# Two stacked cross-attention layers over sixteen batches in hand-synchronised Bass, software-pipelined across five engines

A Trainium2 kernel in raw Bass, reviewed for correctness before it was run.

## The reference

~~~python
import numpy as np
import jax
import jax.numpy as jnp
def _softmax(x, axis=-1):
    return jax.nn.softmax(x, axis=axis)
def _gelu(x):
    return jax.nn.gelu(x, approximate=True)
def _silu(x):
    return jax.nn.silu(x)
def _sigmoid(x):
    return jax.nn.sigmoid(x)
def _layernorm(x, axis=-1, eps=1e-05):
    m = jnp.mean(x, axis=axis, keepdims=True)
    v = jnp.var(x, axis=axis, keepdims=True)
    return (x - m) / jnp.sqrt(v + eps)
def _scatter_add(tgt, idx, src, axis=0):
    return tgt.at[idx].add(src)
def _segment_sum(src, seg, n):
    return jax.ops.segment_sum(src, seg, n)
kernel_name = 'mk_xattn_seq_d2_seqx_r4_d86a6b'
def setup_inputs(seed: int=0):
    np.random.seed(seed)
    _w = jnp.asarray
    def _rec_inputs():
        import jax
        import jax.numpy as jnp
        _rk = jax.random.key(seed)
        x = -0.0003929 + 0.9999 * jax.random.normal(jax.random.fold_in(_rk, 1), (16, 512, 256), jnp.float32)
        _lenS = 512 - jax.random.randint(jax.random.fold_in(_rk, 7), (16,), 0, max(1, 512 // 4) + 1, jnp.int32)
        _lenS2 = 64 - jax.random.randint(jax.random.fold_in(_rk, 8), (16,), 0, max(1, 64 // 4) + 1, jnp.int32)
        _ctx_1024P = jax.random.normal(jax.random.fold_in(_rk, 11), (16, 16, 256), jnp.float32)
        _ctx_1024c = jax.random.dirichlet(jax.random.fold_in(_rk, 511), 0.3 * jnp.ones((16,), jnp.float32), (16, 64))
        _ctx_1024t = jnp.einsum('bsk,bkd->bsd', _ctx_1024c, _ctx_1024P)
        _ctx_1024t = _ctx_1024t * jax.lax.rsqrt(jnp.mean(jnp.square(_ctx_1024t)) + 1e-12) * 0.953939
        ctx_1024 = 0.000227908 + 0.99994 * (_ctx_1024t + 0.3 * jax.random.normal(jax.random.fold_in(_rk, 611), (16, 64, 256), jnp.float32))
        itok_BxS_0_255 = jax.random.randint(jax.random.fold_in(_rk, 12), (16, 512), 0, 64, jnp.int32)
        return (x, ctx_1024, itok_BxS_0_255)
    x, ctx_1024, itok_BxS_0_255 = _rec_inputs()
    def _L0_xattn_setup():
        import jax, jax.numpy as jnp
        import numpy as np
        import math
        EPS_RMS = 1.1920929e-07
        EPS_DEN = 1e-06
        def rmsnorm(x, gamma):
            ms = jnp.mean(x * x, axis=-1, keepdims=True)
            return x * jax.lax.rsqrt(ms + EPS_RMS) * gamma
        key = jax.random.key(seed)
        ks = jax.random.split(key, 8)
        B, T, K, D = (4, 1024, 64, 256)
        x_tokens = jax.random.normal(ks[0], (B, T, D), dtype=jnp.float32)
        ctx = jax.random.normal(ks[1], (B, K, D), dtype=jnp.float32)
        idx = jnp.sort(jax.random.randint(ks[2], (B, T), 0, K), axis=-1)
        s = 1.0 / math.sqrt(D)
        Wq = jax.random.normal(ks[3], (D, D), dtype=jnp.float32) * s
        Wk = jax.random.normal(ks[4], (D, D), dtype=jnp.float32) * s
        Wv = jax.random.normal(ks[5], (D, D), dtype=jnp.float32) * s
        Wo = jax.random.normal(ks[6], (D, D), dtype=jnp.float32) * s
        return {'x_tokens': x_tokens, 'ctx': ctx, 'ctx_index_per_token': idx, 'gamma_q': jnp.ones((D,), jnp.float32), 'gamma_kv': jnp.ones((D,), jnp.float32), 'Wq': Wq, 'Wk': Wk, 'Wv': Wv, 'Wo': Wo}
    _L0_xattn_all = _L0_xattn_setup()
    _L0_xattn_in = {k: v for k, v in _L0_xattn_all.items() if k in ('gamma_q', 'gamma_kv', 'Wq', 'Wk', 'Wv', 'Wo')}
    del _L0_xattn_all
    def _L1_xattn_setup():
        import jax, jax.numpy as jnp
        import numpy as np
        D_MODEL = 256
        PROJ = 256
        LN_EPS = 1e-05
        key = jax.random.key(seed)
        ks = jax.random.split(key, 12)
        B, Q, N = (16, 16, 1024)
        s = 1.0 / np.sqrt(D_MODEL)
        sp = 1.0 / np.sqrt(PROJ)
        return {'virtual_node': jax.random.normal(ks[0], (B, Q, D_MODEL), jnp.float32), 'node_features': jax.random.normal(ks[1], (B, N, D_MODEL), jnp.float32), 'Wq': jax.random.uniform(ks[2], (D_MODEL, PROJ), jnp.float32, -s, s), 'bq': jax.random.uniform(ks[3], (PROJ,), jnp.float32, -s, s), 'Wk': jax.random.uniform(ks[4], (D_MODEL, PROJ), jnp.float32, -s, s), 'bk': jax.random.uniform(ks[5], (PROJ,), jnp.float32, -s, s), 'Wv': jax.random.uniform(ks[6], (D_MODEL, PROJ), jnp.float32, -s, s), 'bv': jax.random.uniform(ks[7], (PROJ,), jnp.float32, -s, s), 'Wf': jax.random.uniform(ks[8], (PROJ, D_MODEL), jnp.float32, -sp, sp), 'bf': jax.random.uniform(ks[9], (D_MODEL,), jnp.float32, -sp, sp), 'ln_gamma': jnp.ones((D_MODEL,), jnp.float32), 'ln_beta': jnp.zeros((D_MODEL,), jnp.float32)}
    _L1_xattn_all = _L1_xattn_setup()
    _L1_xattn_in = {k: v for k, v in _L1_xattn_all.items() if k in ('Wq', 'bq', 'Wk', 'bk', 'Wv', 'bv', 'Wf', 'bf', 'ln_gamma', 'ln_beta')}
    del _L1_xattn_all
    return {'x': x, 'ctx_1024': ctx_1024, 'itok_BxS_0_255': itok_BxS_0_255, 'L0_xattn_gamma_q': _L0_xattn_in['gamma_q'], 'L0_xattn_gamma_kv': _L0_xattn_in['gamma_kv'], 'L0_xattn_Wq': _L0_xattn_in['Wq'], 'L0_xattn_Wk': _L0_xattn_in['Wk'], 'L0_xattn_Wv': _L0_xattn_in['Wv'], 'L0_xattn_Wo': _L0_xattn_in['Wo'], 'L1_xattn_Wq': _L1_xattn_in['Wq'], 'L1_xattn_bq': _L1_xattn_in['bq'], 'L1_xattn_Wk': _L1_xattn_in['Wk'], 'L1_xattn_bk': _L1_xattn_in['bk'], 'L1_xattn_Wv': _L1_xattn_in['Wv'], 'L1_xattn_bv': _L1_xattn_in['bv'], 'L1_xattn_Wf': _L1_xattn_in['Wf'], 'L1_xattn_bf': _L1_xattn_in['bf'], 'L1_xattn_ln_gamma': _L1_xattn_in['ln_gamma'], 'L1_xattn_ln_beta': _L1_xattn_in['ln_beta']}
def reference(x, ctx_1024, itok_BxS_0_255, L0_xattn_gamma_q, L0_xattn_gamma_kv, L0_xattn_Wq, L0_xattn_Wk, L0_xattn_Wv, L0_xattn_Wo, L1_xattn_Wq, L1_xattn_bq, L1_xattn_Wk, L1_xattn_bk, L1_xattn_Wv, L1_xattn_bv, L1_xattn_Wf, L1_xattn_bf, L1_xattn_ln_gamma, L1_xattn_ln_beta):
    import jax
    import jax.numpy as jnp
    def _L0_xattn_ref(x_tokens, ctx, ctx_index_per_token, gamma_q, gamma_kv, Wq, Wk, Wv, Wo):
        import jax, jax.numpy as jnp
        import numpy as np
        import math
        EPS_RMS = 1.1920929e-07
        EPS_DEN = 1e-06
        def rmsnorm(x, gamma):
            ms = jnp.mean(x * x, axis=-1, keepdims=True)
            return x * jax.lax.rsqrt(ms + EPS_RMS) * gamma
        B, T, D = x_tokens.shape
        K = ctx.shape[1]
        H = 16
        hd = D // H
        def split(x):
            return x.reshape(B, -1, H, hd).transpose(0, 2, 1, 3)
        q = split(rmsnorm(x_tokens, gamma_q) @ Wq.T)
        kn = rmsnorm(ctx, gamma_kv)
        k = split(kn @ Wk.T)
        v = split(kn @ Wv.T)
        ctx_pos = jnp.arange(K)[None, None, :]
        mask = (jnp.abs(ctx_pos - ctx_index_per_token[:, :, None]) <= 1)[:, None]
        scores = jnp.einsum('bhqd,bhkd->bhqk', q, k) / math.sqrt(hd)
        w = jnp.square(jax.nn.relu(scores))
        w = jnp.where(mask, w, 0.0)
        denom = jnp.maximum(w.sum(-1, keepdims=True), EPS_DEN)
        out = jnp.einsum('bhqk,bhkd->bhqd', w / denom, v)
        out = out.transpose(0, 2, 1, 3).reshape(B, T, D)
        return x_tokens + out @ Wo.T
    def _L1_xattn_ref(virtual_node, node_features, Wq, bq, Wk, bk, Wv, bv, Wf, bf, ln_gamma, ln_beta):
        import jax, jax.numpy as jnp
        import numpy as np
        D_MODEL = 256
        PROJ = 256
        LN_EPS = 1e-05
        gelu = lambda x: jax.nn.gelu(x, approximate=False)
        q = gelu(jnp.einsum('bqd,dp->bqp', virtual_node, Wq) + bq)
        k = gelu(jnp.einsum('bnd,dp->bnp', node_features, Wk) + bk)
        v = gelu(jnp.einsum('bnd,dp->bnp', node_features, Wv) + bv)
        scores = jnp.einsum('bqp,bnp->bqn', q, k)
        w = jax.nn.softmax(scores, axis=-1)
        attended = jnp.einsum('bqn,bnp->bqp', w, v)
        out = jnp.einsum('bqp,pd->bqd', attended, Wf) + bf
        x = out + virtual_node
        mu = jnp.mean(x, axis=-1, keepdims=True)
        var = jnp.mean(jnp.square(x - mu), axis=-1, keepdims=True)
        return (x - mu) * jax.lax.rsqrt(var + LN_EPS) * ln_gamma + ln_beta
    x = _L0_xattn_ref(x, ctx_1024, itok_BxS_0_255, L0_xattn_gamma_q, L0_xattn_gamma_kv, L0_xattn_Wq, L0_xattn_Wk, L0_xattn_Wv, L0_xattn_Wo)
    x = _L1_xattn_ref(x, ctx_1024, L1_xattn_Wq, L1_xattn_bq, L1_xattn_Wk, L1_xattn_bk, L1_xattn_Wv, L1_xattn_bv, L1_xattn_Wf, L1_xattn_bf, L1_xattn_ln_gamma, L1_xattn_ln_beta)
    return x
_drawn_inputs = setup_inputs
def setup_inputs(seed=0):
    import zlib
    import numpy as np
    out = dict(_drawn_inputs(seed))
    spreads = {'L0_xattn_gamma_q': (1.0, 0.2),
     'L0_xattn_gamma_kv': (1.0, 0.2),
     'L1_xattn_ln_gamma': (1.0, 0.2),
     'L1_xattn_ln_beta': (0.0, 0.1)}
    factors = {'L1_xattn_bq': 8.0, 'L1_xattn_bk': 8.0, 'L1_xattn_bv': 6.521}
    for name, (base, spread) in spreads.items():
        noise = np.random.default_rng([zlib.crc32(name.encode()), seed]).standard_normal(out[name].shape)
        drawn = base * np.exp(spread * noise) if base else spread * noise
        out[name] = jnp.asarray(drawn.astype(out[name].dtype))
    for name, factor in factors.items():
        out[name] = (out[name] * factor).astype(out[name].dtype)
    return out
~~~

## The kernel

A first version; none has passed the check yet.

The kernel fuses a local-window squared-ReLU cross-attention layer with a softmax cross-attention and layer-norm layer. Context keys and values for all sixteen batches are prepared once, with the RMS gammas folded into the weights and the output projection folded into the second layer's values. Each step then runs layer one of batch `f` beside layer two of batch `f - 1`, with explicit semaphores between the engines. To fit SBUF, the prologue's weights and contexts borrow parts of `xT_all`, `w` and `q1T_zT` that are filled with their own data only later.

~~~python
import concourse.bass as bass
from concourse import mybir
from contextlib import ExitStack
B, T, D, K, H = 16, 512, 256, 64, 16
HD = D // H
P = 128
DC = D // P
TT = T // P
PAIRS = H // 2
HPH = H // DC
EPS_RMS = 1.1920929e-07
EPS_DEN = 1e-06
LN_EPS = 1e-05
CT = B * K // P
C_ID, C_HEAD, C_HALF, C_DEN, C_POS, C_END = 0, 128, 136, 138, 234, 236
def xattn_pair(nc: bass.Bass, xT, ctx, ctxT, idx, gq, gkv, wq0T, wk0T, wv0T, wo0T,
               wq1, bq1, wk1, bk1, wv1, bv1, wf1, bf1, ln_g, ln_b, consts, out):
    f32 = mybir.dt.float32
    i32 = mybir.dt.int32
    ALU = mybir.AluOpType
    ACT = mybir.ActivationFunctionType
    AX = mybir.AxisListType
    es = ExitStack()
    with es:
        def sb(name, shape, dt=f32):
            return es.enter_context(nc.sbuf_tensor(name, shape, dt))
        def sem(name):
            return es.enter_context(nc.semaphore(name))
        cst = sb("cst", [P, C_END])
        ident = cst[:, C_ID:C_ID + P]
        head_mask = cst[:, C_HEAD:C_HEAD + HPH]
        half_mask = cst[:, C_HALF:C_HALF + 2]
        den_sel = cst[:, C_DEN:C_DEN + 96].rearrange("p (s c) -> p s c", s=3)
        pos = cst[:, C_POS:C_POS + 1]
        pos1 = cst[:, C_POS + 1:C_POS + 2]
        wts = {n: sb("w_" + n, [P, DC, D]) for n in ("q0", "o0", "q1")}
        vec = sb("vec", [P, 5, DC])
        bf_row = sb("bf_row", [P, D])
        lng_row = sb("lng_row", [P, D])
        lnb_row = sb("lnb_row", [P, D])
        minus_half = sb("minus_half", [P, CT])
        ln_eps = sb("ln_eps", [P, TT])
        xT_all = sb("xT_all", [P, B, DC, T])
        k0T = sb("k0T", [P, DC, B * K])
        v0d = sb("v0d", [P, B, D])
        k1T = sb("k1T", [P, DC, B * K + K])
        vfd = sb("vfd", [P, B, D])
        kblk = sb("kblk", [P, DC, HPH * K])
        vblk = sb("vblk", [P, PAIRS, 2 * HD])
        vf = sb("vf", [P, D])
        idx_sb = sb("idx_sb", [P, T], i32)
        above = sb("above", [P, T])
        mask = sb("mask", [P, T])
        q0T = sb("q0T", [P, DC, T])
        xsq = sb("xsq", [P, DC, T])
        w = sb("w", [P, PAIRS, T])
        den_sb = sb("den_sb", [P, T])
        dmin = sb("dmin", [P, TT])
        dcl = sb("dcl", [P, TT, H])
        rden = sb("rden", [P, TT, H])
        rexp = sb("rexp", [P, TT, D])
        rep_sb = sb("rep_sb", [P, DC, T])
        oT_xpT = sb("oT_xpT", [P, 2, DC, T])
        oT, xpT = oT_xpT[:, 0, :, :], oT_xpT[:, 1, :, :]
        q1T_zT = sb("q1T_zT", [P, 2, DC, T])
        q1T, zT = q1T_zT[:, 0, :, :], q1T_zT[:, 1, :, :]
        smax = sb("smax", [P, TT])
        sdiff = sb("sdiff", [P, TT, K])
        ex = sb("ex", [P, TT, K])
        ssum = sb("ssum", [P, TT])
        rsum = sb("rsum", [P, TT])
        en = sb("en", [P, TT, 2 * K])
        eT = sb("eT", [P, T])
        stats = sb("stats", [P, TT, 6])
        mean_gap, nmean2, m2_sum, gap_sq, var = (sb(n, [P, TT]) for n in ("mean_gap", "nmean2", "m2_sum", "gap_sq", "var"))
        veps = sb("veps", [P, TT])
        rstd = sb("rstd", [P, TT])
        nmean = sb("nmean", [P, TT])
        nbias = sb("nbias", [P, TT])
        zn_zo = sb("zn_zo", [P, 2, TT, D])
        zn, zo = zn_zo[:, 0, :, :], zn_zo[:, 1, :, :]
        ctx_sb = w[:, 0:4, :].rearrange("p a b -> p (a b)").rearrange("p (t d) -> p t d", d=D)
        kn = w[:, 4:8, :].rearrange("p a b -> p (a b)").rearrange("p (t d) -> p t d", d=D)
        ctxT_sb = q1T_zT[:, :, :, :].rearrange("p a b c -> p a (b c)")
        for n, name in enumerate(("k0", "v0", "k1", "v1")):
            wts[name] = xT_all[:, B // 2 - 2 + n // 2, n % 2, :].rearrange("p (c d) -> p c d", c=DC)
        wts["f1"] = xT_all[:, B // 2 - 3, 0, :].rearrange("p (c d) -> p c d", c=DC)
        knT = xT_all[:, B // 2:B // 2 + 4, :, :].rearrange("p a b c -> p (a b c)").rearrange("p (c b j k) -> p c b j k", c=DC, j=2, k=K)
        v1T = xT_all[:, B // 2 + 4:, :, :].rearrange("p a b c -> p (a b c)").rearrange("p (c b j k) -> p c b j k", c=DC, j=2, k=K)
        csq = xsq[:, 0, 0:D]
        cms = sb("cms", [P, CT])
        cmean = sb("cmean", [P, CT])
        crs = sb("crs", [P, CT])
        ps = es.enter_context(nc.psum_tensor("ps", [P, 8, 512], f32))
        consts_in, ctx_in, w0_in, w1_in, x_in, idx_in = map(sem, (
            "consts_in", "ctx_in", "w0_in", "w1_in", "x_in", "idx_in"))
        folded, cms_done, cmean_done, crs_done, kn_done, knT_mm, knT_cp, ev_mm, ev_cp, half_set = map(sem, (
            "folded", "cms_done", "cmean_done", "crs_done", "kn_done", "knT_mm", "knT_cp", "ev_mm", "ev_cp",
            "half_set"))
        en_zero = sem("en_zero")
        kblk_ready, vblk_ready, vf_ready = map(sem, ("kblk_ready", "vblk_ready", "vf_ready"))
        above_ready, mask_ready, xsq_ready = map(sem, ("above_ready", "mask_ready", "xsq_ready"))
        q0_mm, q0_ready, s_mm, relu_done, w_ready = map(sem, ("q0_mm", "q0_ready", "s_mm", "relu_done", "w_ready"))
        den_mm, num_mm, den_cp, denT_mm, dmin_ready, dcl_ready, rden_ready = map(sem, (
            "den_mm", "num_mm", "den_cp", "denT_mm", "dmin_ready", "dcl_ready", "rden_ready"))
        rexp_ready, rep_mm, rep_cp, o_ready = map(sem, ("rexp_ready", "rep_mm", "rep_cp", "o_ready"))
        xp_mm, xp_ready, q1_mm, q1_ready, sc_mm = map(sem, ("xp_mm", "xp_ready", "q1_mm", "q1_ready", "sc_mm"))
        smax_ready, sdiff_ready, ex_ready, ssum_ready, rsum_ready, en_ready = map(sem, (
            "smax_ready", "sdiff_ready", "ex_ready", "ssum_ready", "rsum_ready", "en_ready"))
        eT_mm, eT_ready, att_mm, z_ready, zt_mm = map(sem, ("eT_mm", "eT_ready", "att_mm", "z_ready", "zt_mm"))
        stats_ready, parts_ready, gap_ready, var_ready, veps_ready, rstd_ready, nmean_ready, nbias_ready = map(sem, (
            "stats_ready", "parts_ready", "gap_ready", "var_ready", "veps_ready", "rstd_ready", "nmean_ready", "nbias_ready"))
        zn_ready, zg_ready, zo_ready, out_done = map(sem, ("zn_ready", "zg_ready", "zo_ready", "out_done"))
        block = es.enter_context(nc.Block())
        FIRST_STEADY, LAST_STEADY = 2, B - 1
        def steps(engine, step):
            step(0, None)
            step(1, 0)
            with engine.Fori(FIRST_STEADY, LAST_STEADY) as i:
                step(i, i - 1)
            step(B - 1, B - 2, last=True)
            step(None, B - 1)
        def after(n):
            return n + 1
        @block.sync
        def _(sp):
            sp.dma_start(cst[:, :], consts).then_inc(consts_in, 16)
            sp.dma_start(ctx_sb, ctx.rearrange("(t p) d -> p t d", p=P)).then_inc(ctx_in, 16)
            for i, v in enumerate((gq, gkv, bq1, bk1, bv1)):
                sp.dma_start(vec[:, i, :], v).then_inc(consts_in, 16)
            for n, v in (("k0", wk0T), ("v0", wv0T), ("q0", wq0T), ("o0", wo0T)):
                sp.dma_start(wts[n][:, :, :], v.rearrange("(c p) e -> p c e", p=P)).then_inc(w0_in, 16)
            sp.dma_start(ctxT_sb[:, :, :], ctxT.rearrange("(c p) n -> p c n", p=P)).then_inc(w1_in, 16)
            for n, v in (("k1", wk1), ("v1", wv1), ("f1", wf1), ("q1", wq1)):
                sp.dma_start(wts[n][:, :, :], v.rearrange("(c p) e -> p c e", p=P)).then_inc(w1_in, 16)
            for t, v in ((bf_row, bf1), (lng_row, ln_g), (lnb_row, ln_b)):
                sp.dma_start(t[:, :], v.partition_broadcast(P)).then_inc(w1_in, 16)
            def load(i):
                sp.dma_start(xT_all[:, i, :, :], xT[i].rearrange("(c p) t -> p c t", p=P)).then_inc(x_in, 16)
                sp.dma_start(idx_sb[:, :], idx[i].partition_broadcast(P)).then_inc(idx_in, 16)
            load(0)
            with sp.Fori(1, B) as i:
                sp.wait_ge(x_in, 16 * i)
                sp.wait_ge(mask_ready, i)
                load(i)
        @block.gpsimd
        def _(pool):
            nc.gpsimd.memset(minus_half[:, :], -0.5).then_inc(half_set, 1)
            nc.gpsimd.memset(ln_eps[:, :], LN_EPS).then_inc(half_set, 1)
            nc.gpsimd.memset(en[:, :, :], 0.0).then_inc(en_zero, 1)
            nc.gpsimd.memset(k1T[:, :, B * K:], 0.0).then_inc(en_zero, 1)
            pool.wait_ge(cms_done, CT)
            nc.gpsimd.tensor_scalar(cmean[:, :], cms[:, :], 1.0 / D, EPS_RMS, ALU.mult, ALU.add).then_inc(cmean_done, 1)
            pool.wait_ge(cmean_done, 1)
            pool.wait_ge(half_set, 2)
            nc.gpsimd.tensor_tensor(crs[:, :], cmean[:, :], minus_half[:, :], ALU.pow).then_inc(crs_done, 1)
            def build_kblk(f):
                for g in range(DC):
                    last = nc.gpsimd.tensor_tensor(
                        kblk[:, g, :].rearrange("p (h k) -> p h k", k=K),
                        k0T[:, g, bass.ts(f, K)].unsqueeze(1).broadcast_to([P, HPH, K]),
                        head_mask.unsqueeze(2).broadcast_to([P, HPH, K]), ALU.mult)
                last.then_inc(kblk_ready, 1)
            def build_vblk(f):
                nc.gpsimd.tensor_tensor(
                    vblk[:, :, :].rearrange("p c (j d) -> p c j d", j=2),
                    v0d[:, f, :].rearrange("p (c j d) -> p c j d", j=2, d=HD),
                    half_mask.unsqueeze(1).unsqueeze(3).broadcast_to([P, PAIRS, 2, HD]),
                    ALU.mult).then_inc(vblk_ready, 1)
            pool.wait_ge(consts_in, 16 * 6)
            pool.wait_ge(ev_cp, 4 + B)
            build_kblk(0)
            build_vblk(0)
            pool.wait_ge(ev_cp, 4 + B + 8 + B)
            def step(f, b, last=False):
                if b is not None:
                    if f is None or not (isinstance(b, int) and b == 0):
                        pool.wait_ge(att_mm, b)
                    nc.gpsimd.tensor_copy(vf[:, :], vfd[:, b, :]).then_inc(vf_ready, 1)
                if f is not None and not last:
                    pool.wait_ge(s_mm, 4 * f + 4)
                    build_kblk(f + 1)
                    pool.wait_ge(num_mm, f + 1)
                    build_vblk(f + 1)
                if b is not None:
                    pool.wait_ge(var_ready, b + 1)
                    nc.gpsimd.tensor_tensor(veps[:, :], var[:, :], ln_eps[:, :], ALU.add).then_inc(veps_ready, 1)
                    pool.wait_ge(veps_ready, b + 1)
                    nc.gpsimd.tensor_tensor(rstd[:, :], veps[:, :], minus_half[:, 0:TT], ALU.pow).then_inc(rstd_ready, 1)
                    pool.wait_ge(rstd_ready, b + 1)
                    pool.wait_ge(nmean_ready, b + 1)
                    nc.gpsimd.tensor_tensor(nbias[:, :], nmean[:, :], rstd[:, :], ALU.mult).then_inc(nbias_ready, 1)
                    pool.wait_ge(zn_ready, b + 1)
                    if not (isinstance(b, int) and b == 0):
                        pool.wait_ge(out_done, 16 * b)
                    nc.gpsimd.tensor_tensor(zo[:, :, :], zn[:, :, :],
                                            lng_row[:, :].unsqueeze(1).broadcast_to([P, TT, D]), ALU.mult).then_inc(zg_ready, 1)
                    pool.wait_ge(zg_ready, b + 1)
                    nc.gpsimd.tensor_tensor(zo[:, :, :], zo[:, :, :],
                                            lnb_row[:, :].unsqueeze(1).broadcast_to([P, TT, D]), ALU.add).then_inc(zo_ready, 1)
                    pool.wait_ge(zo_ready, b + 1)
                    pool.dma_start(out[b].rearrange("(j p) d -> p j d", p=P), zo[:, :, :]).then_inc(out_done, 16)
            steps(pool, step)
            pool.wait_ge(out_done, 16 * B)
        @block.tensor
        def _(pe):
            mm = nc.tensor.matmul
            pe.wait_ge(consts_in, 16 * 6)
            for t in range(CT):
                pe.wait_ge(kn_done, t + 1)
                for c in range(DC):
                    if t >= 4 and c == 0:
                        pe.wait_ge(knT_cp, t - 3)
                    last = nc.tensor.transpose(ps[:, t % 4, c * P:(c + 1) * P], kn[:, t, c * P:(c + 1) * P], ident)
                last.then_inc(knT_mm, 1)
            evac = 0
            def bank():
                if evac >= 4:
                    pe.wait_ge(ev_cp, evac - 3)
                return ps[:, 4 + evac % 4, :]
            pe.wait_ge(knT_cp, CT)
            pe.wait_ge(folded, 3)
            pe.wait_ge(w0_in, 16 * 4)
            for e in range(DC):
                for n in range(2):
                    o = bank()
                    for c in range(DC):
                        last = mm(o, wts["k0"][:, c, e * P:(e + 1) * P], knT[:, c, n * 8:(n + 1) * 8, 0, :],
                                  start=(c == 0), stop=(c == DC - 1))
                    last.then_inc(ev_mm, 1)
                    evac += 1
            for i in range(B):
                o = bank()[:, 0:D]
                for c in range(DC):
                    last = mm(o, knT[:, c, i, :, :].rearrange("p j k -> p (j k)"), wts["v0"][:, c, :],
                              start=(c == 0), stop=(c == DC - 1))
                last.then_inc(ev_mm, 1)
                evac += 1
            pe.wait_ge(w1_in, 16 * 8)
            for name in ("k1", "v1"):
                for e in range(DC):
                    for n in range(2):
                        o = bank()
                        for c in range(DC):
                            last = mm(o, wts[name][:, c, e * P:(e + 1) * P], ctxT_sb[:, c, n * 512:(n + 1) * 512],
                                      start=(c == 0), stop=(c == DC - 1))
                        last.then_inc(ev_mm, 1)
                        evac += 1
            pe.wait_ge(ev_cp, evac)
            for i in range(B):
                o = bank()[:, 0:D]
                for c in range(DC):
                    last = mm(o, v1T[:, c, i, :, :].rearrange("p j k -> p (j k)"), wts["f1"][:, c, :],
                              start=(c == 0), stop=(c == DC - 1))
                last.then_inc(ev_mm, 1)
                evac += 1
            pe.wait_ge(ev_cp, evac)
            def project(bank0, weights, moving, done):
                for e in range(DC):
                    for c in range(DC):
                        last = mm(ps[:, bank0 + e, :], weights[:, c, e * P:(e + 1) * P], moving(c),
                                  start=(c == 0), stop=(c == DC - 1))
                last.then_inc(done, 1)
            def scores(f, b, pairs):
                for c in pairs:
                    if c == 2 and b is not None:
                        pe.wait_ge(xp_ready, b + 1)
                    if c >= 4 and c % 2 == 0:
                        pe.wait_ge(relu_done, 4 * f + (c - 4) // 2 + 1)
                    g, h = c // 4, c % 4
                    last = mm(ps[:, c % 4, :], kblk[:, g, h * P:(h + 1) * P], q0T[:, g, :], start=True, stop=True)
                    if c % 2:
                        last.then_inc(s_mm, 1)
            def step(f, b, last=False):
                steady = not isinstance(f if f is not None else b, int)
                if f is not None:
                    pe.wait_ge(x_in, 16 * f + 16)
                    if not (isinstance(f, int) and f < 2):
                        pe.wait_ge(z_ready, f - 1)
                    project(0, wts["q0"], lambda c: xT_all[:, f, c, :], q0_mm)
                if b is not None:
                    pe.wait_ge(o_ready, b + 1)
                    project(2, wts["o0"], lambda c: oT[:, c, :], xp_mm)
                if f is not None:
                    pe.wait_ge(q0_ready, f + 1)
                    pe.wait_ge(kblk_ready, f + 1)
                    scores(f, b, range(0, 4))
                if b is not None:
                    pe.wait_ge(xp_ready, b + 1)
                    if not (isinstance(b, int) and b < 1):
                        pe.wait_ge(zn_ready, b)
                    project(6, wts["q1"], lambda c: xpT[:, c, :], q1_mm)
                if f is not None:
                    scores(f, b, range(4, PAIRS))
                if b is not None:
                    pe.wait_ge(q1_ready, b + 1)
                    for j in range(TT):
                        for c in range(DC):
                            mmi = mm(ps[:, 7, j * P:(j + 1) * P], q1T[:, c, j * P:(j + 1) * P],
                                     k1T[:, c, bass.ds(b * K, 2 * K)], start=(c == 0), stop=(c == DC - 1))
                    mmi.then_inc(sc_mm, 1)
                if f is not None:
                    pe.wait_ge(xsq_ready, f + 1)
                    pe.wait_ge(vblk_ready, f + 1)
                    for g in range(DC):
                        pe.wait_ge(w_ready, 4 * f + 2 * g + 2)
                        for q in range(4):
                            mmi = mm(ps[32 * q:32 * q + 32, 6, :], den_sel[:, g, :], w[:, 4 * g + q, :],
                                     start=(g == 0), stop=(g == DC - 1 and q > 0))
                        if g == DC - 1:
                            for c in range(DC):
                                mmi = mm(ps[0:32, 6, :], den_sel[:, 2, :], xsq[:, c, :], start=False, stop=(c == DC - 1))
                            mmi.then_inc(den_mm, 1)
                        for q in range(4):
                            mmi = mm(ps[32 * q:32 * q + 32, 4 + g, :], vblk[:, 4 * g + q, :], w[:, 4 * g + q, :],
                                     start=True, stop=True)
                    mmi.then_inc(num_mm, 1)
                if b is not None:
                    pe.wait_ge(en_ready, b + 1)
                    for j in range(TT):
                        mmi = nc.tensor.transpose(ps[:, 7, j * P:(j + 1) * P], en[:, j, :], ident)
                    mmi.then_inc(eT_mm, 1)
                if f is not None:
                    pe.wait_ge(den_cp, f + 1)
                    for j in range(TT):
                        mmi = nc.tensor.transpose(ps[:, 6, j * P:(j + 1) * P], den_sb[:, j * P:(j + 1) * P], ident)
                    mmi.then_inc(denT_mm, 1)
                if b is not None:
                    pe.wait_ge(eT_ready, b + 1)
                    pe.wait_ge(vf_ready, b + 1)
                    for e in range(DC):
                        mmi = mm(ps[:, e, :], vf[:, e * P:(e + 1) * P], eT[:, :], start=True, stop=True)
                    mmi.then_inc(att_mm, 1)
                if f is not None:
                    pe.wait_ge(rexp_ready, f + 1)
                    for g in range(DC):
                        for j in range(TT):
                            mmi = nc.tensor.transpose(
                                ps[:, 2 + g, j * P:(j + 1) * P],
                                rexp[:, j, g * P:(g + 1) * P], ident)
                    mmi.then_inc(rep_mm, 1)
                if b is not None:
                    pe.wait_ge(z_ready, b + 1)
                    for j in range(TT):
                        for c in range(DC):
                            mmi = nc.tensor.transpose(ps[:, 6 + j // 2, (j % 2) * D + c * P:(j % 2) * D + (c + 1) * P],
                                                      zT[:, c, j * P:(j + 1) * P], ident)
                    mmi.then_inc(zt_mm, 1)
            steps(pe, step)
        @block.scalar
        def _(act):
            act.wait_ge(ctx_in, 16)
            for t in range(CT):
                if t:
                    act.wait_ge(cms_done, t)
                nc.scalar.activation(csq, ctx_sb[:, t, :], ACT.Square, accum_out=cms[:, t:t + 1]).then_inc(cms_done, 1)
            for t in range(CT):
                act.wait_ge(knT_mm, t + 1)
                for c in range(DC):
                    last = nc.scalar.activation(
                        knT[:, c, 2 * t:2 * t + 2, :, :],
                        ps[:, t % 4, c * P:(c + 1) * P].rearrange("p (b k) -> p b k", k=K).unsqueeze(2).broadcast_to([P, 2, 2, K]),
                        ACT.Copy)
                last.then_inc(knT_cp, 1)
            n = 0
            for e in range(DC):
                for h in range(2):
                    act.wait_ge(ev_mm, n + 1)
                    nc.scalar.activation(k0T[:, e, h * 512:(h + 1) * 512], ps[:, 4 + n % 4, :], ACT.Copy).then_inc(ev_cp, 1)
                    n += 1
            for i in range(B):
                act.wait_ge(ev_mm, n + 1)
                nc.scalar.activation(v0d[:, i, :], ps[:, 4 + n % 4, 0:D], ACT.Copy).then_inc(ev_cp, 1)
                n += 1
            for e in range(DC):
                for h in range(2):
                    act.wait_ge(ev_mm, n + 1)
                    nc.scalar.activation(k1T[:, e, h * 512:(h + 1) * 512], ps[:, 4 + n % 4, :], ACT.Gelu,
                                         bias=vec[:, 3, e:e + 1]).then_inc(ev_cp, 1)
                    n += 1
            for e in range(DC):
                for h in range(2):
                    act.wait_ge(ev_mm, n + 1)
                    nc.scalar.activation(
                        v1T[:, e, 8 * h:8 * h + 8, :, :],
                        ps[:, 4 + n % 4, :].rearrange("p (b k) -> p b k", k=K).unsqueeze(2).broadcast_to([P, 8, 2, K]),
                        ACT.Gelu, bias=vec[:, 4, e:e + 1]).then_inc(ev_cp, 1)
                    n += 1
            def square(f, k):
                act.wait_ge(relu_done, 4 * f + k + 1)
                nc.scalar.activation(w[:, 2 * k:2 * k + 2, :], w[:, 2 * k:2 * k + 2, :], ACT.Square).then_inc(w_ready, 1)
            def step(f, b, last=False):
                if f is not None:
                    act.wait_ge(x_in, 16 * f + 16)
                    if not (isinstance(f, int) and f == 0):
                        act.wait_ge(den_mm, f)
                    nc.scalar.activation(xsq[:, :, :], xT_all[:, f, :, :], ACT.Square).then_inc(xsq_ready, 1)
                    act.wait_ge(q0_mm, f + 1)
                    nc.scalar.activation(q0T[:, :, :], ps[:, 0:2, :], ACT.Copy).then_inc(q0_ready, 1)
                    square(f, 0)
                    square(f, 1)
                if b is not None:
                    act.wait_ge(q1_mm, b + 1)
                    for e in range(DC):
                        i = nc.scalar.activation(q1T[:, e, :], ps[:, 6 + e, :], ACT.Gelu, bias=vec[:, 2, e:e + 1])
                    i.then_inc(q1_ready, 1)
                if f is not None:
                    square(f, 2)
                    square(f, 3)
                if b is not None:
                    act.wait_ge(sdiff_ready, b + 1)
                    nc.scalar.activation(ex[:, :, :], sdiff[:, :, :], ACT.Exp).then_inc(ex_ready, 1)
                if f is not None:
                    act.wait_ge(den_mm, f + 1)
                    nc.scalar.activation(den_sb[:, :], ps[:, 6, :], ACT.Copy).then_inc(den_cp, 1)
                if b is not None:
                    act.wait_ge(eT_mm, b + 1)
                    nc.scalar.activation(eT[:, :], ps[:, 7, :], ACT.Copy).then_inc(eT_ready, 1)
                if f is not None:
                    act.wait_ge(rep_mm, f + 1)
                    nc.scalar.activation(rep_sb[:, :, :], ps[:, 2:4, :], ACT.Copy).then_inc(rep_cp, 1)
                if b is not None:
                    act.wait_ge(zt_mm, b + 1)
                    act.wait_ge(nbias_ready, b + 1)
                    if not (isinstance(b, int) and b == 0):
                        act.wait_ge(zg_ready, b)
                    for j in range(TT):
                        i = nc.scalar.activation(zn[:, j, :], ps[:, 6 + j // 2, (j % 2) * D:(j % 2 + 1) * D], ACT.Identity,
                                                 bias=nbias[:, j:j + 1], scale=rstd[:, j:j + 1])
                    i.then_inc(zn_ready, 1)
            steps(act, step)
        @block.vector
        def _(dve):
            V = nc.vector
            dve.wait_ge(consts_in, 16 * 6)
            dve.wait_ge(w0_in, 16 * 4)
            for n, g in (("k0", 1), ("v0", 1), ("q0", 0)):
                for c in range(DC):
                    last = V.tensor_scalar(wts[n][:, c, :], wts[n][:, c, :], vec[:, g, c:c + 1], None, ALU.mult)
                last.then_inc(folded, 1)
            dve.wait_ge(crs_done, 1)
            for t in range(CT):
                V.tensor_scalar(kn[:, t, :], ctx_sb[:, t, :], crs[:, t:t + 1], None, ALU.mult).then_inc(kn_done, 1)
            n = 4 + B + 8
            dve.wait_ge(w1_in, 16 * 8)
            for i in range(B):
                dve.wait_ge(ev_mm, n + 1)
                V.tensor_tensor(vfd[:, i, :], ps[:, 4 + n % 4, 0:D], bf_row[:, :], ALU.add).then_inc(ev_cp, 1)
                n += 1
            dve.wait_ge(en_zero, 2)
            def relu_mask(f, k):
                dve.wait_ge(s_mm, 4 * f + k + 1)
                V.scalar_tensor_tensor(w[:, 2 * k:2 * k + 2, :], ps[:, 2 * (k % 2):2 * (k % 2) + 2, :], 0.0,
                                       mask[:, :].unsqueeze(1).broadcast_to([P, 2, T]), ALU.max, ALU.mult).then_inc(relu_done, 1)
            def step(f, b, last=False):
                if f is not None:
                    dve.wait_ge(idx_in, 16 * f + 16)
                    V.tensor_scalar(above[:, :], idx_sb[:, :], pos, -1.0, ALU.subtract, ALU.is_ge).then_inc(above_ready, 1)
                    dve.wait_ge(above_ready, f + 1)
                    V.scalar_tensor_tensor(mask[:, :], idx_sb[:, :], pos1, above[:, :], ALU.is_le, ALU.mult).then_inc(mask_ready, 1)
                if b is not None:
                    dve.wait_ge(xp_mm, b + 1)
                    V.tensor_tensor(xpT[:, :, :], ps[:, 2:4, :], xT_all[:, b, :, :], ALU.add).then_inc(xp_ready, 1)
                if f is not None:
                    dve.wait_ge(mask_ready, f + 1)
                    if not (isinstance(f, int) and f == 0):
                        dve.wait_ge(num_mm, f)
                    for k in range(4):
                        relu_mask(f, k)
                if b is not None:
                    dve.wait_ge(sc_mm, b + 1)
                    sc = ps[:, 7, :].rearrange("p (j n) -> p j n", n=P)[:, :, 0:K]
                    V.tensor_reduce(smax[:, :], sc, AX.X, ALU.max).then_inc(smax_ready, 1)
                    dve.wait_ge(smax_ready, b + 1)
                    V.tensor_tensor(sdiff[:, :, :], sc, smax[:, :].unsqueeze(2).broadcast_to([P, TT, K]),
                                    ALU.subtract).then_inc(sdiff_ready, 1)
                    dve.wait_ge(ex_ready, b + 1)
                    V.tensor_reduce(ssum[:, :], ex[:, :, :], AX.X, ALU.add).then_inc(ssum_ready, 1)
                    dve.wait_ge(ssum_ready, b + 1)
                    V.reciprocal(rsum[:, :], ssum[:, :]).then_inc(rsum_ready, 1)
                    dve.wait_ge(rsum_ready, b + 1)
                    V.tensor_tensor(en[:, :, 0:K], ex[:, :, :], rsum[:, :].unsqueeze(2).broadcast_to([P, TT, K]),
                                    ALU.mult).then_inc(en_ready, 1)
                if f is not None:
                    dve.wait_ge(denT_mm, f + 1)
                    dT = ps[:, 6, :].rearrange("p (j q r) -> p j q r", j=TT, q=4)
                    V.tensor_scalar(dmin[:, :], dT[:, :, 0, 4], 16.0 * EPS_DEN / D, 16.0 * EPS_DEN * EPS_RMS,
                                    ALU.mult, ALU.add).then_inc(dmin_ready, 1)
                    dve.wait_ge(dmin_ready, f + 1)
                    for g in range(DC):
                        i = V.tensor_tensor(dcl[:, :, HPH * g:HPH * (g + 1)].rearrange("p j (q i) -> p j q i", i=2),
                                            dT[:, :, :, 2 * g:2 * g + 2],
                                            dmin[:, :].unsqueeze(2).unsqueeze(3).broadcast_to([P, TT, 4, 2]), ALU.max)
                    i.then_inc(dcl_ready, 1)
                    dve.wait_ge(dcl_ready, f + 1)
                    V.reciprocal(rden[:, :, :], dcl[:, :, :]).then_inc(rden_ready, 1)
                    dve.wait_ge(rden_ready, f + 1)
                    V.tensor_copy(rexp[:, :, :].rearrange("p j (h d) -> p j h d", d=HD),
                                  rden[:, :, :].unsqueeze(3).broadcast_to([P, TT, H, HD])).then_inc(rexp_ready, 1)
                if b is not None:
                    dve.wait_ge(att_mm, b + 1)
                    V.tensor_tensor(zT[:, :, :], ps[:, 0:2, :], xpT[:, :, :], ALU.add).then_inc(z_ready, 1)
                if f is not None:
                    dve.wait_ge(rep_cp, f + 1)
                    dve.wait_ge(num_mm, f + 1)
                    V.tensor_tensor(oT[:, :, :], ps[:, 4:6, :], rep_sb[:, :, :], ALU.mult).then_inc(o_ready, 1)
                if b is not None:
                    dve.wait_ge(zt_mm, b + 1)
                    for j in range(TT):
                        i = V.bn_stats(stats[:, j, :], ps[:, 6 + j // 2, (j % 2) * D:(j % 2 + 1) * D])
                    i.then_inc(stats_ready, 1)
                    dve.wait_ge(stats_ready, b + 1)
                    mean_e, m2_e, mean_o, m2_o = (stats[:, :, i] for i in (1, 2, 4, 5))
                    V.tensor_tensor(mean_gap[:, :], mean_e, mean_o, ALU.subtract)
                    V.scalar_tensor_tensor(nmean2[:, :], mean_e, -1.0, mean_o, ALU.mult, ALU.subtract)
                    V.tensor_tensor(m2_sum[:, :], m2_e, m2_o, ALU.add).then_inc(parts_ready, 1)
                    dve.wait_ge(parts_ready, b + 1)
                    V.scalar_tensor_tensor(gap_sq[:, :], mean_gap[:, :], 0.25, mean_gap[:, :], ALU.mult, ALU.mult).then_inc(gap_ready, 1)
                    V.tensor_scalar(nmean[:, :], nmean2[:, :], 0.5, None, ALU.mult).then_inc(nmean_ready, 1)
                    dve.wait_ge(gap_ready, b + 1)
                    V.scalar_tensor_tensor(var[:, :], m2_sum[:, :], 1.0 / D, gap_sq[:, :], ALU.mult, ALU.add).then_inc(var_ready, 1)
            steps(dve, step)
def shape_constants():
    import numpy as np
    c = np.zeros((P, C_END), np.float32)
    r = np.arange(P)
    c[r, C_ID + r] = 1.0
    c[r, C_HEAD + r // HD] = 1.0
    c[r, C_HALF + r // K] = 1.0
    for s in range(2):
        c[r, C_DEN + 32 * s + 2 * s + r // K] = 1.0
    c[:, C_DEN + 64 + 4] = 1.0
    c[:, C_POS] = r % K
    c[:, C_POS + 1] = r % K + 1
    return c
def kernel(**inputs):
    import numpy as np
    import concourse.bacc as bacc
    from concourse.bass_utils import run_bass_kernel_spmd
    a = {k: np.asarray(v) for k, v in inputs.items()}
    def by_partition(v):
        return np.ascontiguousarray(v.reshape(DC, P).T)
    ctx = a["ctx_1024"].reshape(B * K, D)
    arrays = {
        "xT": a["x"].transpose(0, 2, 1), "ctx": ctx, "ctxT": ctx.T, "idx": a["itok_BxS_0_255"],
        "gq": by_partition(a["L0_xattn_gamma_q"]), "gkv": by_partition(a["L0_xattn_gamma_kv"]),
        "wq0T": a["L0_xattn_Wq"].T, "wk0T": a["L0_xattn_Wk"].T, "wv0T": a["L0_xattn_Wv"].T, "wo0T": a["L0_xattn_Wo"].T,
        "wq1": a["L1_xattn_Wq"], "bq1": by_partition(a["L1_xattn_bq"]),
        "wk1": a["L1_xattn_Wk"], "bk1": by_partition(a["L1_xattn_bk"]),
        "wv1": a["L1_xattn_Wv"], "bv1": by_partition(a["L1_xattn_bv"]),
        "wf1": a["L1_xattn_Wf"], "bf1": a["L1_xattn_bf"],
        "ln_g": a["L1_xattn_ln_gamma"], "ln_b": a["L1_xattn_ln_beta"],
        "consts": shape_constants(),
    }
    arrays = {k: np.ascontiguousarray(v) for k, v in arrays.items()}
    nc = bacc.Bacc("TRN2", target_bir_lowering=False, num_devices=1)
    args = [nc.dram_tensor(k, v.shape, mybir.dt.from_np(v.dtype), kind="ExternalInput").ap() for k, v in arrays.items()]
    args.append(nc.dram_tensor("out", (B, T, D), mybir.dt.float32, kind="ExternalOutput").ap())
    xattn_pair(nc, *args)
    r = run_bass_kernel_spmd(nc, [arrays], core_ids=[0])
    return r.results[0]["out"]
~~~

## The check

The check is the build for the chip, then a run in the instruction-level simulator with its race detector on. The run must end, and the outputs must be finite and agree with the reference within bounds. The ways it can end:

A. it passes
B. a data race: two accesses to the same memory (SBUF, PSUM or DRAM) that nothing orders, a PSUM bank conflict among them
C. a semaphore race: a wait that different increments can meet, or an increment or clear that is not ordered with a wait and can change what the wait sees
D. deadlock or hang: instructions wait on each other for ever, whether the build finds the cycle, the simulator stops, or the run times out
E. NaN or inf turns up in an output or on the way
F. wrong values: finite, but they differ from the reference by more than the check allows
G. a read of memory that was never written or still holds another tile's data, or an access out of bounds
H. the build refuses the kernel: no space, an operand or instruction that the hardware rules do not allow, or a check of the builder such as low-precision accumulation
I. the chip stops the program with an error

## The review, before the run

**Borrowed SBUF.** `k0`, `v0`, `k1`, `v1` and `f1` sit in batches 5 to 7 of `xT_all`; `knT` and `v1T` sit in 8 to 15. Only `load(0)` is unguarded. `load(i)` needs `mask_ready >= i`, and DVE writes its first mask after waiting for all 44 `ev_mm`, so every matmul that reads a borrowed region has finished. `w` (holding `ctx_sb`, `kn`) is rewritten after `s_mm`, which PE raises after its prologue. `csq` in `xsq` is ordered through `cms_done`, `crs_done`, `kn_done` and `knT_mm`. Allocation is about 204,200 bytes per partition plus padding, below 208 KiB.

**Prologue counts.** `consts_in` gets 6 DMAs, `w0_in` 4, `w1_in` 8, and each is waited on at its total. `ev_cp` has two incrementers: ACT gives 28, DVE gives 16. PE waits for 28 before the first `f1` matmul, and DVE needs that matmul's `ev_mm`, so the two sets cannot mix. `bank()` waits `evac - 3`, correct for four rotating banks.

**PSUM, steady step.**
- Banks 0,1: q0, scores, att. The guards are `z_ready >= f - 1`, `q0_ready`, `relu_done 4f+1` and `w_ready 4f+4`.
- Banks 2,3: o0, scores, rep. `xp_ready` guards pair 2 and `relu_done 4f+2` guards pair 6. `w_ready` precedes rep; `o_ready` follows `rep_cp`.
- Banks 4,5: num is rewritten after `o_ready` of the previous batch.
- Banks 6,7: q1 waits `zn_ready >= b`, which also implies `bn_stats` finished, through var, rstd and nbias. `q1_ready` precedes sc and den. `den_cp` precedes denT. `rexp_ready` and `eT_ready` precede the zT transposes.

No two engines meet in a bank: ACT reads bank 7 for eT while PE writes denT in bank 6 and DVE reads bank 6 only after `denT_mm`.

**SBUF reuse.** `kblk` waits `s_mm 4f+4`; `vblk` waits `num_mm f+1`; `vf` waits `att_mm b`; `xsq` waits `den_mm f`; `zn` waits `zg_ready b`; `zo` waits `out_done 16b`. `rep_sb` is protected because `rep_mm(f)` follows PE's wait on `o_ready` for `f - 1`. `idx_sb` is reloaded after `mask_ready`.

**Deadlock.** Following one step, each wait is met by an earlier item of the engine's own or another engine's step or by earlier work. Pool builds `kblk` and `vblk` for `f + 1` before it waits for `var_ready`. The peeled steps skip the right waits, and the last build is for batch 15.

**Uninitialised reads.** `en` and the `k1T` tail are zeroed, and DVE waits `en_zero` 2. At `b = 15` the key slice ends at 1088, the tensor's width. The den matmuls cover all 128 rows of bank 6.

**Layout and numerics.** Head `8g + 2q + i` agrees in `kblk`, `vblk`, `den_sel` and `dcl`. The floor `16*EPS_DEN*(sum/D + EPS_RMS)` absorbs the omitted query RMS and the 1/4 score scale. The mask gives `|pos - idx| <= 1`. Adding `bf_row` to the values is valid because softmax weights sum to one. The variance from even and odd statistics is right if fields 2 and 5 hold sums of squared deviations. The exponent's argument is at most zero and `dcl` is positive.

**Least trust.** The denominator in bank 6 keeps four groups open at once, `start=(g == 0)` on `ps[32 * q:32 * q + 32, 6, :]`. If a start cleared the whole bank, quadrants 0 to 2 would lose their first heads. The Trainium skill's PSUM page says a start clears only the quadrants the output writes, so each sum survives. The num groups use other banks. The remaining doubt is builder acceptance: output base partition 96 (the skill's TensorE page lists it as legal), `ALU.pow` on GpSimd, and register-indexed matmul operands.

A 0.68, B 0.06, C 0.04, D 0.03, E 0.01, F 0.06, G 0.02, H 0.09, I 0.01

Forecast: A

## The result

The version passed the check.

## Why

The pass is one run of the whole kernel. No run with a part left out is shown, so every slip below is argued from the code and was not run.

**Four sums in bank 6.** The line `start=(g == 0)` opens one group in each 32-row quadrant, and the `xsq` sum joins quadrant 0 with `start=False`. A start clears written-bits only in the quadrants its output covers, as the PSUM page named in the review says. Had it covered the whole bank, the start for `q = 3` would clear the other quadrants. The `g = 1` matmuls would then put zeros in those quadrants' rows of the `g = 0` heads, because the matching columns of `den_sel[:, 1, :]` are zero. Those denominators would fall to the floor and the result would be far off. The agreeing output fits the per-quadrant rule.

**Borrowed `xT_all`.** `sp.wait_ge(mask_ready, i)` holds each later load. DVE first raises `mask_ready` after waiting for all 44 `ev_mm` (4 + 16 + 8 + 16). Waiting on `x_in` alone would let loads 5 to 7 overwrite weights, and loads 8 to 15 overwrite `knT` and `v1T`, during the prologue.

**`ev_cp` with two incrementers.** ACT gives 28 and DVE 16. `pe.wait_ge(ev_cp, evac)` before the `f1` loop separates them. Without it `bank()` would ask only for 25 at `evac = 28`. The first `f1` output also reads the `e = 1`, `h = 0` part of `v1T`, whose copy is the 27th increment. That is a data race, and increments of both engines could then meet one wait.

**Banks 6 and 7 across steps.** `pe.wait_ge(zn_ready, b)` precedes `project(6, wts["q1"], ...)`. In steps with an `f`, PE has already waited for `q0_ready`, and ACT issues that copy after the previous `zn`. In `step(None, B - 1)` there is no `q0_ready`. There the `zn_ready` wait alone keeps the batch-14 normalisation reads ahead of the batch-15 q1 writes. The same chain reaches back through `nbias_ready` and `rstd_ready`, so `var` and `nmean` are not rewritten while Pool still reads them.

**Padding.** PE transposes all 128 columns of `en`, while DVE writes only `0:K`. The memset and `dve.wait_ge(en_zero, 2)` make the other half zero. Unwritten bytes would be NaN in the simulator. At `b = 15` the key slice ends at 1088, exactly the width of `k1T`, whose tail is also cleared.

**One PSUM input per Vector instruction.** `oT` multiplies `ps[:, 4:6, :]` by `rep_sb`, an SBUF copy. Reading `ps[:, 2:4, :]` directly would give the instruction two PSUM inputs, which the same PSUM page limits to one.

**Numerics.** The unnormalised query and the omitted 1/4 score scale together multiply `w` by `16 * (mean square + EPS_RMS)`. The floor `dmin` carries the same factor, so the ratio matches the reference and no reciprocal meets zero.

**Not settled.** The pass does not show which waits are redundant, how far the values lie from the bounds, or whether other inputs would agree as well.

## On a chip

The Trainium skill's page "ScalarE: Activation LUTs" reports table-based results that are not fp32-exact, with exp measured up to 165 ULP off. No chip run is shown, so accuracy and timing there are not run.

## The review in hindsight

The forecast was right. The deciding step was the bank 6 analysis: the review named the one place where four accumulation groups are open together, worked out what a whole-bank clear would destroy, and closed it with the per-quadrant rule. It also counted `ev_cp` as 28 and 16 and found the wait that keeps the two incrementers apart.

Three points were thinner. The deadlock paragraph states a conclusion without laying out the engine orders. The `zn_ready` guard is quoted for the banks, but the review does not say that it also protects `var` and `nmean`, nor that the final peeled step is where it carries the most weight. The variance was left conditional on the meaning of the `bn_stats` fields; the agreeing output supports that reading.

## What to carry to other kernels

When several accumulation groups are open together in a PSUM bank, check that each start touches only its own 32-partition quadrants, and work out which sums a wider clear would lose. When a buffer borrows space that a later load fills, find the wait that stands between the last borrowed read and that load. When two engines increment one semaphore, look for a wait at the exact total of the first before the second can begin. In a peeled pipeline, check the final step separately, because an order implied by another engine's work in the steady loop may be missing there.
